# A change to a kernel

A Trainium2 kernel in raw Bass. Each change is traced through the code before it is run; then its result is given, and at the end why.

## The inputs

The reference program's inputs, by name, type and shape:

~~~text
x: float32 [2, 1024, 256]
ctx_1024: float32 [2, 64, 256]
g_xattn: float32 [1]
g_ffn: float32 [1]
L0_xattn_Wq: float32 [256, 16, 64]
L0_xattn_bq: float32 [16, 64]
L0_xattn_Wk: float32 [256, 16, 64]
L0_xattn_bk: float32 [16, 64]
L0_xattn_Wv: float32 [256, 16, 64]
L0_xattn_bv: float32 [16, 64]
L0_xattn_Wo: float32 [16, 64, 256]
L0_xattn_bo: float32 [256]
L0_ffn_W_gate_router: float32 [256, 8]
L0_ffn_expert_bias: float32 [8]
L0_ffn_Wg: float32 [8, 256, 192]
L0_ffn_Wu: float32 [8, 256, 192]
L0_ffn_Wd: float32 [8, 192, 256]
L0_ffn_Wg_s: float32 [256, 192]
L0_ffn_Wu_s: float32 [256, 192]
L0_ffn_Wd_s: float32 [192, 256]
~~~

## The kernel

This version passes the check below. Parts that the changes do not touch are left out, as marked.

~~~python
from contextlib import ExitStack
import concourse.bass as bass
from concourse import mybir
F32 = mybir.dt.float32
F32R = mybir.dt.float32r
I32 = mybir.dt.int32
ALU = mybir.AluOpType
ACT = mybir.ActivationFunctionType
AX_X = mybir.AxisListType.X
P = 128
B, SEQ, D = 2, 1024, 256
KV = 64
H, DH = 16, 64
HP = H // 2
HK = H * KV
KC = D // P
E, F = 8, 192
FH = F // 2
TOKENS = B * SEQ
T = TOKENS // P
TB = SEQ // P
TOPK = 2
SLOT_TILES = (TOKENS * TOPK + E * (P - 1)) // P
Q = SLOT_TILES + 1
RING = 4
LN_EPS = 1e-5
ROUTE_EPS = 1e-20
FAR = 8192.0
BIG = 3.0e38
def flamingo_layer(nc, x, ctx_kv, g_xattn, g_ffn, Wq, bq, Wk, bk, Wv, bv, Wo, bo,
                   W_router, expert_bias, Wg, Wu, Wd, Wg_s, Wu_s, Wd_s, out):
    stack = ExitStack()
    with stack:
        def sb(name, shape, dt=F32):
            return stack.enter_context(nc.sbuf_tensor(name, shape, dt))
        def sem(name):
            return stack.enter_context(nc.semaphore(name))
        x_sb = sb("x_sb", [P, T, D])
# ... lines 39 to 49 left out
        bo_row = sb("bo_row", [P, D])
        gates = sb("gates", [P, 2])
        tgate = sb("tgate", [P, 2])
        half_tgf = sb("half_tgf", [P, 1])
# ... lines 54 to 60 left out
        xnT_hi = [sb(f"xnT_hi{q}", [P, KC, P], F32R) for q in range(2)]
        xnT_lo = [sb(f"xnT_lo{q}", [P, KC, P], F32R) for q in range(2)]
        prob = [sb(f"prob{q}", [P, HK]) for q in range(2)]
        row_max = sb("row_max", [P, H])
        row_sum = sb("row_sum", [P, H])
        row_inv = sb("row_inv", [P, H])
        pT_hi = sb("pT_hi", [P, HP, P], F32R)
        pT_lo = sb("pT_lo", [P, HP, P], F32R)
# ... lines 69 to 80 left out
        tanh_g = sb("tanh_g", [P, F])
# ... lines 82 to 127 left out
        y_sb = [sb(f"y_sb{k}", [P, D]) for k in range(RING)]
        exp_neg = sb("exp_neg", [P, T, E])
        fold = ExitStack()
        def fb(name, shape, dt=F32):
            return fold.enter_context(nc.sbuf_tensor(name, shape, dt))
# ... lines 133 to 156 left out
        bank = [stack.enter_context(nc.psum_tensor(f"bank{i}", [P, 512], F32)) for i in range(2, 8)]
        scores_ps = stack.enter_context(nc.psum_tensor("scores_ps", [P, HK], F32))
        pT_ps = bank[0:2]
        att_ps, xT_ps, h_ps, hy_ps = bank[2], bank[3], bank[4], bank[5]
# ... lines 161 to 167 left out
        xn2_dram = nc.dram_tensor("xn2_dram", [TOKENS, D], F32, kind="Internal").ap()
        routed_dram = nc.dram_tensor("routed_dram", [TOPK * TOKENS, D], F32, kind="Internal").ap()
# ... lines 170 to 228 left out
        xn_done = sem("xn_done")
        xb_done = sem("xb_done")
        xT_done = sem("xT_done")
        xT_hi_done = sem("xT_hi_done")
        xT_lo_done = sem("xT_lo_done")
        scores_done = sem("scores_done")
        max_done = sem("max_done")
        sub_done = sem("sub_done")
        exp_done = sem("exp_done")
# ... lines 238 to 240 left out
        pT_done = sem("pT_done")
        pT_hi_done = sem("pT_hi_done")
        pT_lo_done = sem("pT_lo_done")
# ... lines 244 to 248 left out
        xn2_done = sem("xn2_done")
# ... lines 250 to 253 left out
        h_done = sem("h_done")
        logit_done = sem("logit_done")
        tanh_done = sem("tanh_done")
        gact_done = sem("gact_done")
        hid_done = sem("hid_done")
        hT_done = sem("hT_done")
        hT_hi_done = sem("hT_hi_done")
        hT_lo_done = sem("hT_lo_done")
        y_done = sem("y_done")
        yadd_done = sem("yadd_done")
        raw_loaded = [sem("raw_loaded0"), sem("raw_loaded1")]
        w_hi_done = sem("w_hi_done")
        w_lo_done = sem("w_lo_done")
        out_stored = sem("out_stored")
        NG = 2
        GC = HP // NG
        def token_loop(eng, step):
            for t in range(-3, 4):
                step(t, t % 2, None)
            with eng.Fori(0, E // 2) as i:
                for k in range(2):
                    step(4 + 2 * i + k, k, i)
            for t in range(4 + E, T + 2):
                step(t, t % 2, None)
        def expert_loop(eng, step):
            turns = (SLOT_TILES - 3 - 2 * RING) // RING
            for j in range(-3, 2 * RING):
                step(j, j % RING, None)
            with eng.Fori(0, turns) as i:
                for k in range(RING):
                    step(RING * (i + 2) + k, k, i)
            for j in range(RING * (turns + 2), SLOT_TILES + 2):
                step(j, j % RING, None)
        def in_tiles(j):
            return not isinstance(j, int) or 0 <= j < SLOT_TILES
        def scatter_wait(eng, d, kd, k, i):
            if i is None:
                after(eng, scattered[kd], 16 * (d // RING))
            else:
                eng.wait_ge(scattered[kd], 16 * (i + (1 if k == 0 else 2)))
        def inside(t):
            return not isinstance(t, int) or 0 <= t < T
        def after(eng, s, n):
            if not isinstance(n, int) or n > 0:
                eng.wait_ge(s, n)
        def store(sp, c):
            b, t = c // (TB // 2), 2 * c % TB
            sp.dma_start(out[b, t * P:(t + 2) * P, :].rearrange("(t p) d -> p t d", p=P),
                         x_sb[:, 2 * c:2 * c + 2, :]).then_inc(out_stored, 16)
        block = stack.enter_context(nc.Block())
        @block.sync
        def _(sp):
# ... lines 306 to 310 left out
            sp.dma_start(Wq_sb[:, :, :], Wq.rearrange("(k p) h f -> p k (h f)", p=P)).then_inc(ld_q, 16)
            sp.dma_start(x_sb[:, 0:TB, :], x[0].rearrange("(t p) d -> p t d", p=P)).then_inc(ld_x[0], 16)
            sp.dma_start(Wv_sb[:, :, :], Wv.rearrange("(k p) h f -> p k (h f)", p=P)).then_inc(ld_vo, 16)
            sp.dma_start(Wo_sb[:, :, :], Wo.rearrange("(c p) f d -> (p f) c d", p=2)).then_inc(ld_vo, 16)
# ... lines 315 to 321 left out
            def step(t, q, i):
                if i is not None:
                    e = 2 * i + q
                    sp.wait_ge(xb_done, t + 1)
                    for half, W in enumerate((Wg, Wu)):
                        sp.dma_start(raw_w[q][:, :, half * F:(half + 1) * F],
                                     W[bass.ds(e, 1), :, :].rearrange("o (k p) f -> p (o k) f", p=P)).then_inc(raw_loaded[q], 16)
                if isinstance(t, int) and T - 4 <= t < T:
                    n = t - (T - 4)
                    if n < 2:
                        sp.wait_ge(w_lo_done, E)
                    else:
                        sp.wait_ge(wd_lo_done, n - 1)
                    sp.dma_start(raw_d[n % 2][:, :, :],
                                 Wd[2 * n:2 * n + 2].rearrange("e (k p) d -> p (e k) d", p=FH)).then_inc(ld_d[n % 2], 16)
                w = t - 1
                if inside(w):
                    sp.wait_ge(xn2_done, w + 1)
                    sp.dma_start(xn2_dram[bass.ds(w * P, P), :], xn2[1 - q][:, :]).then_inc(xn2_stored[1 - q], 16)
# ... lines 341 to 357 left out
        def _(pool):
# ... lines 359 to 395 left out
            pool.wait_ge(mv1_done, T)
            nc.gpsimd.tensor_scalar(ve1[:, :], mv1[:, :, 1], LN_EPS, None, ALU.add).then_inc(ln1_step, 1)
            pool.wait_ge(ln1_step, 1)
            nc.gpsimd.tensor_tensor(rstd1[:, :], ve1[:, :], minus_half[:, :], ALU.pow).then_inc(ln1_step, 1)
            pool.wait_ge(ln1_step, 2)
            nc.gpsimd.tensor_tensor(shift1[:, :], mv1[:, :, 0], rstd1[:, :], ALU.mult).then_inc(ln1_step, 1)
            pool.wait_ge(ln1_step, 3)
            nc.gpsimd.tensor_scalar(shift1[:, :], shift1[:, :], -1.0, None, ALU.mult).then_inc(ln1_step, 1)
            pool.wait_ge(ln1_step, 4)
            pool.wait_ge(ld_misc, 64)
            def step(t, q, i):
                w, m, u = t - 1, t + 1, t + 1
                if inside(w):
                    pool.wait_ge(mv2_done, w + 1)
                    after(pool, xn2_done, w)
                    nc.gpsimd.tensor_tensor(ve2[:, :], mv2[:, 1:2], eps_col[:, :], ALU.add).then_inc(ln2_step, 1)
                    nc.gpsimd.tensor_tensor(neg_mean2[:, :], mv2[:, 0:1], minus_one[:, :], ALU.mult).then_inc(ln2_step, 1)
                    pool.wait_ge(ln2_step, 4 * w + 1)
                    nc.gpsimd.tensor_tensor(rstd2[:, :], ve2[:, :], minus_half[:, 0:1], ALU.pow).then_inc(ln2_step, 1)
                    pool.wait_ge(ln2_step, 4 * w + 3)
                    nc.gpsimd.tensor_tensor(shift2[:, :], neg_mean2[:, :], rstd2[:, :], ALU.mult).then_inc(ln2_step, 1)
                if inside(u):
                    pool.wait_ge(xn_done, u + 1)
                    nc.gpsimd.tensor_tensor(x_sb[:, bass.ds(u, 1), :], x_sb[:, bass.ds(u, 1), :], bo_row[:, :],
                                            ALU.add).then_inc(xb_done, 1)
                if inside(m):
                    pool.wait_ge(inv_done, m + 1)
                    pr = prob[1 - q][:, :].rearrange("p (h k) -> p h k", k=KV)
                    nc.gpsimd.tensor_tensor(pr, pr, row_inv[:, :].unsqueeze(2).to_broadcast([P, H, KV]),
                                            ALU.mult).then_inc(norm_done, 1)
                if i is not None:
                    e = 2 * i + q
                    pool.wait_ge(w_hi_done, e + 1)
                    nc.gpsimd.tensor_tensor(W_lo[:, bass.ds(KC * e, KC), :], raw_w[q],
                                            W_hi[:, bass.ds(KC * e, KC), :].bitcast(F32), ALU.subtract).then_inc(w_lo_done, 1)
                if isinstance(t, int) and T - 2 <= t < T + 2:
                    n = t - (T - 2)
                    part = slice(4 * n, 4 * n + 4)
                    pool.wait_ge(wd_hi_done, n + 1)
                    nc.gpsimd.tensor_tensor(Wd_lo[:, part, :], raw_d[n % 2][:, :, :],
                                            Wd_hi[:, part, :].bitcast(F32), ALU.subtract).then_inc(wd_lo_done, 1)
            token_loop(pool, step)
            def hold():
                pool.sem_inc(pool_held, 1)
            for q in range(2):
                pool.wait_ge(xn2_stored[q], 16 * (T // 2))
            def expert_step(j, k, i):
                n, s = j + 3, j - 2
                kn, ks = (k + 3) % RING, (k - 2) % RING
                if in_tiles(n):
                    after(pool, gT_done, j)
                    pool.wait_ge(gat_idx_done, n + 1)
                    hold()
                    nc.gpsimd.indirect_dma_start(xg[kn][:, :], None, xn2_dram[:, :],
                                                 bass.IndirectOffsetOnAxis(ap=gat_idx[kn][:, 0:1], axis=0)).then_inc(gathered[kn], 16)
                if in_tiles(s):
                    pool.wait_ge(sct_idx_done, s + 1)
                    pool.wait_ge(ycopy_done, s + 1)
                    hold()
                    nc.gpsimd.indirect_dma_start(routed_dram[:, :], bass.IndirectOffsetOnAxis(ap=sct_idx[ks][:, 0:1], axis=0),
                                                 y_sb[ks][:, :], None, bounds_check=TOPK * TOKENS - 1,
                                                 oob_is_err=False).then_inc(scattered[ks], 16)
            expert_loop(pool, expert_step)
        @block.scalar
        def _(act):
            act.wait_ge(ld_misc, 64)
            nc.scalar.activation(tgate[:, :], gates[:, :], ACT.Tanh).then_inc(gates_done, 1)
            act.wait_ge(gates_done, 1)
            nc.scalar.activation(bo_row[:, :], bo_row[:, :], ACT.Copy, scale=tgate[:, 0:1]).then_inc(gates_done, 1)
            nc.scalar.activation(half_tgf[:, :], tgate[:, 1:2], ACT.Copy, scale=0.5).then_inc(gates_done, 1)
            for j in range(HP // 2):
                act.wait_ge(wqT_ps, j + 1)
                nc.scalar.activation(WqT[:, 2 * j:2 * j + 2, :], bank[j][:, :].rearrange("p (c d) -> p c d", c=2),
                                     ACT.Copy).then_inc(wqT_done, 1)
            j = 0
            for kc in range(KC):
                for g in range(NG):
                    for p in range(2):
                        act.wait_ge(A_ps, j + 1)
                        nc.scalar.activation(A_out(A_hi, kc, g, p), A_in(fold_bank(bank, scores_ps, j)),
                                             ACT.Copy).then_inc(A_hi_done, 1)
                        j += 1
            j = 0
            for g in range(NG):
                for p in range(2):
                    act.wait_ge(sbias_ps, j + 1)
                    nc.scalar.activation(S_out(score_bias, g, p, 0), S_in(fold_bank(bank, scores_ps, j), 0),
                                         ACT.Copy).then_inc(sbias_hi, 1)
                    j += 1
            for j in range(2 * HP):
                c, p = j // 2, j % 2
                act.wait_ge(B_ps, j + 1)
                nc.scalar.activation(B_hi[64 * p:64 * p + 64, :, c, :],
                                     fold_bank(bank, scores_ps, j)[64 * p:64 * p + 64, :].rearrange("p (b d) -> p b d", b=B),
                                     ACT.Copy, scale=tgate[64 * p:64 * p + 64, 0:1]).then_inc(B_hi_done, 1)
            act.wait_ge(ld_sh, 64)
            nc.scalar.activation(Wsh_hi[:, :, :], raw_sh[:, :, :], ACT.Copy).then_inc(wsh_hi_done, 1)
            nc.scalar.activation(Wds_hi[:, :, :], raw_ds[:, :, :], ACT.Copy).then_inc(wsh_hi_done, 1)
            act.wait_ge(const_route, 10)
            nc.scalar.activation(upper[:, :], upper_f[:, :], ACT.Copy).then_inc(mask_done, 1)
            act.wait_ge(ln1_step, 4)
            def step(t, q, i):
                u, v, m, w, n = t + 2, t - 2, t + 1, t - 1, t + 3
                if inside(t):
                    for h in range(2):
                        act.wait_ge(pT_done, 2 * t + h + 1)
                        if h == 0:
                            after(act, att_done, t)
                        nc.scalar.activation(pT_hi[:, 4 * h:4 * h + 4, :],
                                             pT_ps[h][:, :].rearrange("p (c s) -> p c s", c=4),
                                             ACT.Copy).then_inc(pT_hi_done, 1)
                if inside(u):
                    act.wait_ge(xT_done, u + 1)
                    after(act, scores_done, u - 1)
                    nc.scalar.activation(xnT_hi[q][:, :, :], xT_ps[:, 0:D].rearrange("p (k s) -> p k s", k=KC),
                                         ACT.Copy).then_inc(xT_hi_done, 1)
                if inside(n):
                    after(act, xT_done, n - 1)
                    nc.scalar.activation(xn[1 - q][:, :], x_sb[:, bass.ds(n, 1), :], ACT.Identity,
                                         scale=rstd1[:, bass.ds(n, 1)], bias=shift1[:, bass.ds(n, 1)]).then_inc(xn_done, 1)
                if inside(w):
                    after(act, x2T_done, w - 1)
                    if isinstance(w, int):
                        after(act, xn2_stored[1 - q], 16 * (w // 2))
                    else:
                        act.wait_ge(xn2_stored[1 - q], 8 * (w - (1 - q)))
                    act.wait_ge(ln2_step, 4 * w + 4)
                    nc.scalar.activation(xn2[1 - q][:, :], x_sb[:, bass.ds(w, 1), :], ACT.Identity,
                                         scale=rstd2[:, 0:1], bias=shift2[:, 0:1]).then_inc(xn2_done, 1)
                if inside(v):
                    act.wait_ge(h_done, v + 1)
                    nc.scalar.activation(exp_neg[:, bass.ds(v, 1), :], h_ps[:, 2 * F:2 * F + E], ACT.Exp,
                                         scale=-1.0).then_inc(logit_done, 1)
                    after(act, gact_done, v)
                    nc.scalar.activation(tanh_g[:, :], h_ps[:, 0:F], ACT.Tanh, scale=0.5).then_inc(tanh_done, 1)
                if inside(m):
                    act.wait_ge(sub_done, m + 1)
                    nc.scalar.activation(prob[1 - q][:, :], prob[1 - q][:, :], ACT.Exp).then_inc(exp_done, 1)
                if inside(v):
                    act.wait_ge(hT_done, v + 1)
                    after(act, y_done, v)
                    nc.scalar.activation(hT_hi[:, :, :], hy_ps[0:FH, 0:2 * P].rearrange("p (k s) -> p k s", k=2),
                                         ACT.Copy).then_inc(hT_hi_done, 1)
                if inside(w):
                    act.wait_ge(x2T_done, w + 1)
                    after(act, h_done, w - 1)
                    nc.scalar.activation(xn2T_hi[1 - q][:, :, :], xT_ps[:, 0:D].rearrange("p (k s) -> p k s", k=KC),
                                         ACT.Copy).then_inc(x2T_hi_done, 1)
                if i is not None:
                    act.wait_ge(raw_loaded[q], 32 * (i + 1))
                    nc.scalar.activation(W_hi[:, bass.ds(KC * (2 * i + q), KC), :], raw_w[q], ACT.Copy).then_inc(w_hi_done, 1)
                if isinstance(t, int) and T - 2 <= t < T + 2:
                    n = t - (T - 2)
                    part = slice(4 * n, 4 * n + 4)
                    act.wait_ge(ld_d[n % 2], 16 * (n // 2 + 1))
                    act.wait_ge(scores_done, T)
                    nc.scalar.activation(Wd_hi[:, part, :], raw_d[n % 2][:, :, :], ACT.Copy).then_inc(wd_hi_done, 1)
            token_loop(act, step)
            def expert_step(j, k, i):
                n, d = j + 1, j - 1
                if in_tiles(n):
                    act.wait_ge(gT_done, n + 1)
                    after(act, eh_done, n - 1)
                    nc.scalar.activation(xnT_hi[(k + 1) % 2][:, :, :],
                                         gT_ps[(k + 1) % 2][:, 0:D].rearrange("p (k s) -> p k s", k=KC),
                                         ACT.Copy).then_inc(gT_hi_done, 1)
                if in_tiles(d):
                    act.wait_ge(ehT_done, d + 1)
                    after(act, ey_done, d)
                    nc.scalar.activation(hT_hi[:, :, :], ehT_ps[(k + 1) % 2][0:FH, 0:2 * P].rearrange("p (k s) -> p k s", k=2),
                                         ACT.Copy).then_inc(ehT_hi_done, 1)
                if in_tiles(j):
                    act.wait_ge(eh_done, j + 1)
                    after(act, ehid_done, j)
                    nc.scalar.activation(gate_act[:, :], eh_ps[k % 2][:, 0:F], ACT.Silu).then_inc(esilu_done, 1)
            expert_loop(act, expert_step)
        @block.vector
        def _(dve):
# ... lines 574 to 582 left out
            for kc in range(KC):
                for g in range(NG):
                    for p in range(2):
                        dve.wait_ge(A_hi_done, j + 1)
                        nc.vector.tensor_tensor(A_out(A_lo, kc, g, p), A_in(fold_bank(bank, scores_ps, j)),
                                                A_out(A_hi, kc, g, p).bitcast(F32), ALU.subtract).then_inc(A_done, 1)
                        j += 1
            j = 0
            for g in range(NG):
                for p in range(2):
                    dve.wait_ge(sbias_hi, j + 1)
                    nc.vector.tensor_tensor(S_out(score_bias, g, p, 32), S_in(fold_bank(bank, scores_ps, j), 32),
                                            S_out(score_bias, g, p, 32).bitcast(F32), ALU.subtract).then_inc(sbias_done, 1)
                    j += 1
            for t in range(T):
                if t % TB == 0:
                    dve.wait_ge(ld_x[t // TB], 16)
                nc.vector.bn_stats(stats1[:, t, :], x_sb[:, t, :]).then_inc(stats1_done, 1)
            for t in range(T):
                dve.wait_ge(stats1_done, t + 1)
                nc.vector.bn_aggr(mv1[:, t, :], stats1[:, t, :]).then_inc(mv1_done, 1)
            for c in range(HP):
                dve.wait_ge(kv_ps, NG + c // GC + 1)
                nc.vector.tensor_scalar(vT[:, c, :], bank[4 + c // GC][:, (c % GC) * P:(c % GC + 1) * P],
                                        bias_cols[:, 2 * HP + c:2 * HP + c + 1], None, ALU.add).then_inc(kv_done, 1)
            for j in range(2 * HP):
                c, p = j // 2, j % 2
                rows = slice(64 * p, 64 * p + 64)
                dve.wait_ge(B_hi_done, j + 1)
                nc.vector.scalar_tensor_tensor(out=B_lo[rows, :, c, :],
                                               in0=fold_bank(bank, scores_ps, j)[rows, :].rearrange("p (b d) -> p b d", b=B),
                                               scalar=tgate[rows, 0:1], in1=B_hi[rows, :, c, :].bitcast(F32),
                                               op0=ALU.mult, op1=ALU.subtract).then_inc(B_done, 1)
            dve.wait_ge(wsh_hi_done, 1)
            nc.vector.tensor_tensor(Wsh_lo[:, :, :], raw_sh[:, :, :], Wsh_hi[:, :, :].bitcast(F32),
                                    ALU.subtract).then_inc(wsh_done, 1)
            dve.wait_ge(wsh_hi_done, 2)
            nc.vector.tensor_tensor(Wds_lo[:, :, :], raw_ds[:, :, :], Wds_hi[:, :, :].bitcast(F32),
                                    ALU.subtract).then_inc(wsh_done, 1)
            def step(t, q, i):
                u, v, m, w = t + 2, t - 2, t + 1, t - 1
                if inside(m):
                    dve.wait_ge(scores_done, m + 1)
                    after(dve, sub_done, m)
                    sc = scores_ps[:, :].rearrange("p (h k) -> p h k", k=KV)
                    nc.vector.tensor_reduce(row_max[:, :], sc, AX_X, ALU.max).then_inc(max_done, 1)
                    dve.wait_ge(max_done, m + 1)
                    after(dve, pT_done, 2 * m - 2)
                    nc.vector.tensor_tensor(prob[1 - q][:, :].rearrange("p (h k) -> p h k", k=KV), sc,
                                            row_max[:, :].unsqueeze(2).to_broadcast([P, H, KV]),
                                            ALU.subtract).then_inc(sub_done, 1)
                if inside(u):
                    dve.wait_ge(xT_hi_done, u + 1)
                    nc.vector.tensor_tensor(xnT_lo[q][:, :, :], xT_ps[:, 0:D].rearrange("p (k s) -> p k s", k=KC),
                                            xnT_hi[q][:, :, :].bitcast(F32), ALU.subtract).then_inc(xT_lo_done, 1)
                if inside(t):
                    for h in range(2):
                        dve.wait_ge(pT_hi_done, 2 * t + h + 1)
                        nc.vector.tensor_tensor(pT_lo[:, 4 * h:4 * h + 4, :],
                                                pT_ps[h][:, :].rearrange("p (c s) -> p c s", c=4),
                                                pT_hi[:, 4 * h:4 * h + 4, :].bitcast(F32),
                                                ALU.subtract).then_inc(pT_lo_done, 1)
                if inside(m):
                    dve.wait_ge(exp_done, m + 1)
                    after(dve, inv_done, m)
                    nc.vector.tensor_reduce(row_sum[:, :], prob[1 - q][:, :].rearrange("p (h k) -> p h k", k=KV),
                                            AX_X, ALU.add).then_inc(sum_done, 1)
                    dve.wait_ge(sum_done, m + 1)
                    after(dve, norm_done, m)
                    nc.vector.reciprocal(row_inv[:, :], row_sum[:, :]).then_inc(inv_done, 1)
                if inside(v):
                    dve.wait_ge(tanh_done, v + 1)
                    after(dve, hid_done, v)
                    nc.vector.scalar_tensor_tensor(out=gate_act[:, :], in0=tanh_g[:, :], scalar=1.0, in1=h_ps[:, 0:F],
                                                   op0=ALU.add, op1=ALU.mult).then_inc(gact_done, 1)
                    dve.wait_ge(gact_done, v + 1)
                    after(dve, hT_done, v)
                    nc.vector.tensor_tensor(hid[:, :], gate_act[:, :], h_ps[:, F:2 * F], ALU.mult).then_inc(hid_done, 1)
                    dve.wait_ge(hT_hi_done, v + 1)
                    nc.vector.tensor_tensor(hT_lo[:, :, :], hy_ps[0:FH, 0:2 * P].rearrange("p (k s) -> p k s", k=2),
                                            hT_hi[:, :, :].bitcast(F32), ALU.subtract).then_inc(hT_lo_done, 1)
                if inside(w):
                    dve.wait_ge(x2T_hi_done, w + 1)
                    nc.vector.tensor_tensor(xn2T_lo[1 - q][:, :, :], xT_ps[:, 0:D].rearrange("p (k s) -> p k s", k=KC),
                                            xn2T_hi[1 - q][:, :, :].bitcast(F32), ALU.subtract).then_inc(x2T_lo_done, 1)
                if inside(t):
                    dve.wait_ge(att_done, t + 1)
                    dve.wait_ge(xb_done, t + 1)
                    nc.vector.tensor_tensor(x_sb[:, bass.ds(t, 1), :], att_ps[:, 0:D], x_sb[:, bass.ds(t, 1), :],
                                            ALU.add).then_inc(x2_done, 1)
                    dve.wait_ge(x2_done, t + 1)
                    after(dve, mv2_done, t)
                    carry_waits()
                    nc.vector.bn_stats(stats2[:, :], x_sb[:, bass.ds(t, 1), :]).then_inc(stats2_done, 1)
                    dve.wait_ge(stats2_done, t + 1)
                    after(dve, ln2_step, 4 * t)
                    carry_waits()
                    nc.vector.bn_aggr(mv2[:, :], stats2[:, :]).then_inc(mv2_done, 1)
                if inside(v):
                    dve.wait_ge(y_done, v + 1)
                    dve.wait_ge(xn2_done, v + 1)
                    nc.vector.scalar_tensor_tensor(out=x_sb[:, bass.ds(v, 1), :], in0=hy_ps[:, 0:D],
                                                   scalar=half_tgf[:, 0:1], in1=x_sb[:, bass.ds(v, 1), :],
                                                   op0=ALU.mult, op1=ALU.add).then_inc(yadd_done, 1)
            def carry_waits():
                nc.vector.tensor_copy(carrier[:, :], ident[:, 0:1])
            dve.wait_ge(gates_done, 3)
            dve.wait_ge(const_step, 5)
            token_loop(dve, step)
            steps = [0]
            def chain(ins):
                steps[0] += 1
                ins.then_inc(route_step, 1)
                dve.wait_ge(route_step, steps[0])
            def over_t(ap):
                return ap.unsqueeze(1).to_broadcast([P, T, E])
            def over_e(ap):
                return ap.unsqueeze(2).to_broadcast([P, T, E])
            dve.wait_ge(logit_done, T)
            dve.wait_ge(const_route, 10)
            dve.wait_ge(ld_misc, 64)
# ... lines 704 to 717 left out
            nc.vector.tensor_reduce(mask_sum[:, :], mask[:, :, :].bitcast(F32).rearrange("p t e -> p e t"),
                                    AX_X, ALU.add).then_inc(mask_done, 1)
            nc.vector.tensor_scalar(not_after[:, :, :], not_after[:, :, :], 0.0, None, ALU.is_le)
            for k in range(TOPK):
# ... lines 722 to 748 left out
            for n in range(TOPK * T):
                nc.vector.tensor_scalar(onehot_p[:, n, :], iota_p[:, :], slot_p[:, n:n + 1], None, ALU.is_equal)
                nc.vector.tensor_scalar(onehot_q[:, n, :], iota_q[:, :], slot_q[:, n:n + 1], pair_row[:, n:n + 1],
                                        ALU.is_equal, ALU.mult).then_inc(onehot_done, 1)
            chain(nc.vector.tensor_tensor(tile_cmp[:, :, :], iota_q[0:1, :].unsqueeze(2).to_broadcast([1, Q, E]),
                                          end_f[0:1, :].unsqueeze(1).to_broadcast([1, Q, E]), ALU.is_ge))
            chain(nc.vector.tensor_reduce(tile_e[:, :], tile_cmp[:, :, :], AX_X, ALU.add))
            nc.vector.tensor_scalar(tile_row[:, :], tile_e[:, :], float(E - 1), float(KC), ALU.min,
                                    ALU.mult).then_inc(tile_row_done, 1)
            dve.wait_ge(table_ps_done, 1)
            chain(nc.vector.tensor_copy(table[:, :], table_ps))
            chain(nc.vector.tensor_scalar(src_i[:, :], table[:, :], -1.0, 0.0, ALU.add, ALU.max))
            nc.vector.tensor_scalar(src_i[:, :], src_i[:, :], TOKENS - 1, None, ALU.bitwise_and).then_inc(src_done, 1)
            chain(nc.vector.tensor_scalar(pad_far[:, :], table[:, :], 0.0, FAR, ALU.is_equal, ALU.mult))
            nc.vector.scalar_tensor_tensor(out=dst_i[:, :], in0=table[:, :], scalar=-1.0, in1=pad_far[:, :],
                                           op0=ALU.add, op1=ALU.add).then_inc(dst_done, 1)
            dve.wait_ge(src_done, 1)
            dve.wait_ge(dst_done, 1)
            def expert_step(j, k, i):
                n, d, g = j + 1, j - 1, j + 3
                kd, kg, kx = (k - 1) % RING, (k + 3) % RING, (k + 1) % 2
                if in_tiles(g):
                    if i is None:
                        after(dve, gathered[kg], 16 * (g // RING))
                    else:
                        dve.wait_ge(gathered[kg], 16 * (i + (2 if k == 0 else 3)))
                    nc.vector.tensor_copy(gat_idx[kg][:, :], src_i[:, bass.ds(g, 1)]).then_inc(gat_idx_done, 1)
                if in_tiles(n):
                    dve.wait_ge(gT_hi_done, n + 1)
                    nc.vector.tensor_tensor(xnT_lo[kx][:, :, :], gT_ps[kx][:, 0:D].rearrange("p (k s) -> p k s", k=KC),
                                            xnT_hi[kx][:, :, :].bitcast(F32), ALU.subtract).then_inc(gT_lo_done, 1)
                if in_tiles(d):
                    dve.wait_ge(ehT_hi_done, d + 1)
                    nc.vector.tensor_tensor(hT_lo[:, :, :], ehT_ps[kx][0:FH, 0:2 * P].rearrange("p (k s) -> p k s", k=2),
                                            hT_hi[:, :, :].bitcast(F32), ALU.subtract).then_inc(ehT_lo_done, 1)
                if in_tiles(j):
                    dve.wait_ge(esilu_done, j + 1)
                    after(dve, ehT_done, j)
                    nc.vector.tensor_tensor(hid[:, :], gate_act[:, :], eh_ps[k % 2][:, F:2 * F], ALU.mult).then_inc(ehid_done, 1)
                if in_tiles(d):
                    scatter_wait(dve, d, kd, k, i)
                    nc.vector.tensor_copy(sct_idx[kd][:, :], dst_i[:, bass.ds(d, 1)]).then_inc(sct_idx_done, 1)
                    dve.wait_ge(ey_done, d + 1)
                    nc.vector.tensor_copy(y_sb[kd][:, :], ey_ps[kx][:, 0:D]).then_inc(ycopy_done, 1)
            expert_loop(dve, expert_step)
            for c in range(T // 2):
                dve.wait_ge(routed_loaded[c % 2], 32 * (c // 2 + 1))
                for k in range(TOPK):
                    for h in range(2):
# ... lines 798 to 800 left out
                        nc.vector.scalar_tensor_tensor(out=x_sb[:, t, :], in0=routed_in[c % 2][:, 2 * k + h, :],
                                                       scalar=weight[k][:, t:t + 1], in1=x_sb[:, t, :],
                                                       op0=ALU.mult, op1=ALU.add).then_inc(add_step, 1)
        @block.tensor
        def _(pe):
# ... lines 806 to 811 left out
            def project(W_sb):
                for g in range(NG):
                    for c in range(g * GC, (g + 1) * GC):
                        for k in range(KC):
                            mm = nc.tensor.matmul(bank[4 + g][:, (c % GC) * P:(c % GC + 1) * P],
                                                  W_sb[:, k, c * P:(c + 1) * P], ctxT[:, k, :],
                                                  start=(k == 0), stop=(k == KC - 1))
                    mm.then_inc(kv_ps, 1)
# ... lines 820 to 868 left out
            def split_product(out_ap, a_hi, a_lo, b_hi, b_lo, first, last):
                nc.tensor.matmul(out_ap, a_hi, b_hi, start=first, stop=False)
                nc.tensor.matmul(out_ap, a_hi, b_lo, start=False, stop=False)
                return nc.tensor.matmul(out_ap, a_lo, b_hi, start=False, stop=last)
            def step(t, q, i):
                u, v, w = t + 2, t - 2, t - 1
                if inside(t):
                    pe.wait_ge(norm_done, t + 1)
                    for h in range(2):
                        after(pe, pT_lo_done, 2 * t - 1 + h)
                        for c in range(4):
                            mm = nc.tensor.transpose(pT_ps[h][:, c * P:(c + 1) * P],
                                                     prob[q][:, (4 * h + c) * P:(4 * h + c + 1) * P], ident[:, :])
                        mm.then_inc(pT_done, 1)
                if inside(u):
                    pe.wait_ge(xn_done, u + 1)
                    after(pe, xT_lo_done, u)
                    after(pe, x2T_lo_done, t - 1)
# ... lines 887 to 889 left out
                if inside(v):
# ... lines 891 to 893 left out
                    for k in range(KC):
                        mm = split_product(h_ps[:, 0:2 * F + E], xn2T_hi[q][:, k, :], xn2T_lo[q][:, k, :],
                                           Wsh_hi[:, k, :], Wsh_lo[:, k, :], k == 0, k == KC - 1)
                    mm.then_inc(h_done, 1)
                if inside(u):
                    pe.wait_ge(xT_lo_done, u + 1)
                    after(pe, sub_done, u)
                    b = u // TB
                    for half in range(2):
                        cols = slice(half * 512, half * 512 + 512)
                        acc = scores_ps[:, cols]
                        nc.tensor.matmul(acc, pick_rows[:, :], score_bias[:, bass.ds(b, 1), cols], start=True, stop=False)
                        for k in range(KC):
                            mm = split_product(acc, xnT_hi[q][:, k, :], xnT_lo[q][:, k, :],
                                               A_hi[:, bass.ds(b, 1), k, cols], A_lo[:, bass.ds(b, 1), k, cols],
                                               False, k == KC - 1)
                    mm.then_inc(scores_done, 1)
                if inside(v):
                    pe.wait_ge(hid_done, v + 1)
                    after(pe, yadd_done, v)
                    for k in range(2):
                        mm = nc.tensor.transpose(hy_ps[0:FH, k * P:(k + 1) * P], hid[:, k * FH:(k + 1) * FH], ident[:, :])
                    mm.then_inc(hT_done, 1)
                if inside(w):
                    pe.wait_ge(xn2_done, w + 1)
                    if isinstance(t, int):
                        pe.wait_ge(xT_lo_done, min(t + 3, T))
                    else:
                        pe.wait_ge(xT_lo_done, t + 3)
                    for k in range(KC):
                        mm = nc.tensor.transpose(xT_ps[:, k * P:(k + 1) * P], xn2[1 - q][:, k * P:(k + 1) * P], ident[:, :])
                    mm.then_inc(x2T_done, 1)
                if inside(t):
                    after(pe, x2_done, t)
                    b = t // TB
                    for c in range(HP):
                        if c % 4 == 0:
                            pe.wait_ge(pT_lo_done, 2 * t + c // 4 + 1)
                        mm = split_product(att_ps[:, 0:D], pT_hi[:, c, :], pT_lo[:, c, :],
                                           B_hi[:, bass.ds(b, 1), c, :], B_lo[:, bass.ds(b, 1), c, :],
                                           c == 0, c == HP - 1)
                    mm.then_inc(att_done, 1)
                if inside(v):
                    pe.wait_ge(hT_lo_done, v + 1)
                    for k in range(2):
                        mm = split_product(hy_ps[:, 0:D], hT_hi[:, k, :], hT_lo[:, k, :],
                                           Wds_hi[:, k, :], Wds_lo[:, k, :], k == 0, k == 1)
                    mm.then_inc(y_done, 1)
            token_loop(pe, step)
            pe.wait_ge(mask_done, 2)
            pe.wait_ge(route_step, 14 + 1)
            pe.wait_ge(hid_done, T)
            pe.wait_ge(yadd_done, T)
            flat = mask[:, :, :].rearrange("p t e -> p (t e)")
            nc.tensor.matmul(count_ps, ones_r[:, :].bitcast(F32), mask_sum[:, :], start=True, stop=True)
            nc.tensor.matmul(bank[4][:, 0:T * E], upper[:, :], flat, start=True, stop=False, skip_group_check=True)
            for d in range(1, T):
                mm = nc.tensor.matmul(bank[4][:, d * E:T * E], ones_r[:, :], flat[:, 0:(T - d) * E],
                                      start=False, stop=(d == T - 1), skip_group_check=True)
            mm.then_inc(rank_ps_done, 1)
            pe.wait_ge(x2T_lo_done, T)
            for n in range(TOPK * T):
# ... lines 956 to 963 left out
            def expert_step(j, k, i):
                n, d = j + 1, j - 1
                kn, kx = (k + 1) % RING, (k + 1) % 2
                if in_tiles(n):
                    if i is None:
                        pe.wait_ge(gathered[kn], 16 * (n // RING + 1))
                    else:
                        pe.wait_ge(gathered[kn], 16 * (i + (4 if k == RING - 1 else 3)))
                    after(pe, gT_lo_done, n - 1)
                    for c in range(KC):
                        mm = nc.tensor.transpose(gT_ps[kx][:, c * P:(c + 1) * P], xg[kn][:, c * P:(c + 1) * P], ident[:, :])
                    mm.then_inc(gT_done, 1)
                if in_tiles(d):
                    pe.wait_ge(ehid_done, d + 1)
                    after(pe, ehT_lo_done, d - 1)
                    for c in range(2):
                        mm = nc.tensor.transpose(ehT_ps[kx][0:FH, c * P:(c + 1) * P], hid[:, c * FH:(c + 1) * FH], ident[:, :])
                    mm.then_inc(ehT_done, 1)
                if in_tiles(j):
                    row = pe.value_load(tile_row[0:1, bass.ds(j, 1)], min_val=0, max_val=KC * (E - 1))
                    pe.wait_ge(gT_lo_done, j + 1)
                    after(pe, ehid_done, j - 1)
                    for c in range(KC):
                        mm = split_product(eh_ps[k % 2][:, 0:2 * F], xnT_hi[k % 2][:, c, :], xnT_lo[k % 2][:, c, :],
                                           W_hi[:, bass.ds(row + c, 1), :], W_lo[:, bass.ds(row + c, 1), :],
                                           c == 0, c == KC - 1)
                    mm.then_inc(eh_done, 1)
                if in_tiles(d):
                    row = pe.value_load(tile_row[0:1, bass.ds(d, 1)], min_val=0, max_val=KC * (E - 1))
                    pe.wait_ge(ehT_lo_done, d + 1)
                    after(pe, ycopy_done, d - 1)
                    for c in range(2):
                        mm = split_product(ey_ps[kx][:, 0:D], hT_hi[:, c, :], hT_lo[:, c, :],
                                           Wd_hi[:, bass.ds(row + c, 1), :], Wd_lo[:, bass.ds(row + c, 1), :],
                                           c == 0, c == 1)
                    mm.then_inc(ey_done, 1)
            expert_loop(pe, expert_step)
def fold_bank(bank, scores_ps, j):
    j = j % 8
    return bank[j][:, :] if j < 6 else scores_ps[:, (j - 6) * 512:(j - 5) * 512]
def A_out(A, kc, g, p):
    return A[:, :, kc, :].rearrange("q b (c p k) -> q b c p k", p=2, k=KV)[:, :, 4 * g:4 * g + 4, p, :]
def A_in(ps):
    return ps.rearrange("q (c b k) -> q b c k", c=4, b=B)
def S_out(R, g, p, row):
    rows = slice(row, 64)
    return R[rows, :, :].rearrange("q b (c p k) -> q b c p k", p=2, k=KV)[:, :, 4 * g:4 * g + 4, p, :]
def S_in(ps, row):
    return ps[row:64, :].rearrange("q (c b k) -> q b c k", c=4, b=B)
_INS = ['x', 'ctx_1024', 'g_xattn', 'g_ffn', 'L0_xattn_Wq', 'L0_xattn_bq', 'L0_xattn_Wk', 'L0_xattn_bk',
        'L0_xattn_Wv', 'L0_xattn_bv', 'L0_xattn_Wo', 'L0_xattn_bo', 'L0_ffn_W_gate_router', 'L0_ffn_expert_bias',
        'L0_ffn_Wg', 'L0_ffn_Wu', 'L0_ffn_Wd', 'L0_ffn_Wg_s', 'L0_ffn_Wu_s', 'L0_ffn_Wd_s']
def kernel(**inputs):
# ... lines 1017 to 1022 left out
    for name in _INS:
        a = _np.ascontiguousarray(inputs[name])
        arrays[f"in_{name}_dram"] = a
        args.append(nc.dram_tensor(f"in_{name}_dram", a.shape, _mybir.dt.from_np(a.dtype), kind="ExternalInput").ap())
    args.append(nc.dram_tensor("out_dram", (B, SEQ, D), F32, kind="ExternalOutput").ap())
# ... lines 1028 to 1031 left out
~~~

## The check

Each version is built for the chip and then run in the instruction-level simulator with its race detector on. The run must end, and the outputs must be finite and agree with the reference within bounds. A version can fail by a data race, a semaphore race, a deadlock, NaN or inf, wrong values, a read of memory that it has not written, or a refusal by the build. The simulator fills memory that was never written with NaN and refuses most reads of bytes that still belong to an earlier tile.

## Change 1, to the kernel above

~~~diff
--- before.py
+++ after.py
@@ -260,6 +260,7 @@
         hT_hi_done = sem("hT_hi_done")
         hT_lo_done = sem("hT_lo_done")
         y_done = sem("y_done")
+        yscale_done = sem("yscale_done")
         yadd_done = sem("yadd_done")
         raw_loaded = [sem("raw_loaded0"), sem("raw_loaded1")]
         w_hi_done = sem("w_hi_done")
@@ -273,7 +274,7 @@
             with eng.Fori(0, E // 2) as i:
                 for k in range(2):
                     step(4 + 2 * i + k, k, i)
-            for t in range(4 + E, T + 2):
+            for t in range(4 + E, T + 3):
                 step(t, t % 2, None)
         def expert_loop(eng, step):
             turns = (SLOT_TILES - 3 - 2 * RING) // RING
@@ -404,7 +405,11 @@
             pool.wait_ge(ln1_step, 4)
             pool.wait_ge(ld_misc, 64)
             def step(t, q, i):
-                w, m, u = t - 1, t + 1, t + 1
+                w, m, u, z = t - 1, t + 1, t + 2, t - 3
+                if inside(u):
+                    pool.wait_ge(xn_done, u + 1)
+                    nc.gpsimd.tensor_tensor(x_sb[:, bass.ds(u, 1), :], x_sb[:, bass.ds(u, 1), :], bo_row[:, :],
+                                            ALU.add).then_inc(xb_done, 1)
                 if inside(w):
                     pool.wait_ge(mv2_done, w + 1)
                     after(pool, xn2_done, w)
@@ -414,15 +419,16 @@
                     nc.gpsimd.tensor_tensor(rstd2[:, :], ve2[:, :], minus_half[:, 0:1], ALU.pow).then_inc(ln2_step, 1)
                     pool.wait_ge(ln2_step, 4 * w + 3)
                     nc.gpsimd.tensor_tensor(shift2[:, :], neg_mean2[:, :], rstd2[:, :], ALU.mult).then_inc(ln2_step, 1)
-                if inside(u):
-                    pool.wait_ge(xn_done, u + 1)
-                    nc.gpsimd.tensor_tensor(x_sb[:, bass.ds(u, 1), :], x_sb[:, bass.ds(u, 1), :], bo_row[:, :],
-                                            ALU.add).then_inc(xb_done, 1)
                 if inside(m):
                     pool.wait_ge(inv_done, m + 1)
                     pr = prob[1 - q][:, :].rearrange("p (h k) -> p h k", k=KV)
                     nc.gpsimd.tensor_tensor(pr, pr, row_inv[:, :].unsqueeze(2).to_broadcast([P, H, KV]),
                                             ALU.mult).then_inc(norm_done, 1)
+                if inside(z):
+                    pool.wait_ge(yscale_done, z + 1)
+                    pool.wait_ge(xn2_done, z + 1)
+                    nc.gpsimd.tensor_tensor(x_sb[:, bass.ds(z, 1), :], y_sb[1 - q][:, :], x_sb[:, bass.ds(z, 1), :],
+                                            ALU.add).then_inc(yadd_done, 1)
                 if i is not None:
                     e = 2 * i + q
                     pool.wait_ge(w_hi_done, e + 1)
@@ -495,7 +501,10 @@
             nc.scalar.activation(upper[:, :], upper_f[:, :], ACT.Copy).then_inc(mask_done, 1)
             act.wait_ge(ln1_step, 4)
             def step(t, q, i):
-                u, v, m, w, n = t + 2, t - 2, t + 1, t - 1, t + 3
+                u, v, m, w, n, z = t + 2, t - 2, t + 1, t - 1, t + 3, t - 3
+                if inside(m):
+                    act.wait_ge(sub_done, m + 1)
+                    nc.scalar.activation(prob[1 - q][:, :], prob[1 - q][:, :], ACT.Exp).then_inc(exp_done, 1)
                 if inside(t):
                     for h in range(2):
                         act.wait_ge(pT_done, 2 * t + h + 1)
@@ -513,6 +522,17 @@
                     after(act, xT_done, n - 1)
                     nc.scalar.activation(xn[1 - q][:, :], x_sb[:, bass.ds(n, 1), :], ACT.Identity,
                                          scale=rstd1[:, bass.ds(n, 1)], bias=shift1[:, bass.ds(n, 1)]).then_inc(xn_done, 1)
+                if inside(z):
+                    act.wait_ge(y_done, z + 1)
+                    after(act, yadd_done, z - 1)
+                    nc.scalar.activation(y_sb[1 - q][:, :], hy_ps[:, 0:D], ACT.Copy,
+                                         scale=half_tgf[:, 0:1]).then_inc(yscale_done, 1)
+                if inside(v):
+                    act.wait_ge(h_done, v + 1)
+                    after(act, gact_done, v)
+                    nc.scalar.activation(tanh_g[:, :], h_ps[:, 0:F], ACT.Tanh, scale=0.5).then_inc(tanh_done, 1)
+                    nc.scalar.activation(exp_neg[:, bass.ds(v, 1), :], h_ps[:, 2 * F:2 * F + E], ACT.Exp,
+                                         scale=-1.0).then_inc(logit_done, 1)
                 if inside(w):
                     after(act, x2T_done, w - 1)
                     if isinstance(w, int):
@@ -522,15 +542,6 @@
                     act.wait_ge(ln2_step, 4 * w + 4)
                     nc.scalar.activation(xn2[1 - q][:, :], x_sb[:, bass.ds(w, 1), :], ACT.Identity,
                                          scale=rstd2[:, 0:1], bias=shift2[:, 0:1]).then_inc(xn2_done, 1)
-                if inside(v):
-                    act.wait_ge(h_done, v + 1)
-                    nc.scalar.activation(exp_neg[:, bass.ds(v, 1), :], h_ps[:, 2 * F:2 * F + E], ACT.Exp,
-                                         scale=-1.0).then_inc(logit_done, 1)
-                    after(act, gact_done, v)
-                    nc.scalar.activation(tanh_g[:, :], h_ps[:, 0:F], ACT.Tanh, scale=0.5).then_inc(tanh_done, 1)
-                if inside(m):
-                    act.wait_ge(sub_done, m + 1)
-                    nc.scalar.activation(prob[1 - q][:, :], prob[1 - q][:, :], ACT.Exp).then_inc(exp_done, 1)
                 if inside(v):
                     act.wait_ge(hT_done, v + 1)
                     after(act, y_done, v)
@@ -621,27 +632,11 @@
                                     ALU.subtract).then_inc(wsh_done, 1)
             def step(t, q, i):
                 u, v, m, w = t + 2, t - 2, t + 1, t - 1
-                if inside(m):
-                    dve.wait_ge(scores_done, m + 1)
-                    after(dve, sub_done, m)
-                    sc = scores_ps[:, :].rearrange("p (h k) -> p h k", k=KV)
-                    nc.vector.tensor_reduce(row_max[:, :], sc, AX_X, ALU.max).then_inc(max_done, 1)
-                    dve.wait_ge(max_done, m + 1)
-                    after(dve, pT_done, 2 * m - 2)
-                    nc.vector.tensor_tensor(prob[1 - q][:, :].rearrange("p (h k) -> p h k", k=KV), sc,
-                                            row_max[:, :].unsqueeze(2).to_broadcast([P, H, KV]),
-                                            ALU.subtract).then_inc(sub_done, 1)
-                if inside(u):
-                    dve.wait_ge(xT_hi_done, u + 1)
-                    nc.vector.tensor_tensor(xnT_lo[q][:, :, :], xT_ps[:, 0:D].rearrange("p (k s) -> p k s", k=KC),
-                                            xnT_hi[q][:, :, :].bitcast(F32), ALU.subtract).then_inc(xT_lo_done, 1)
-                if inside(t):
-                    for h in range(2):
-                        dve.wait_ge(pT_hi_done, 2 * t + h + 1)
-                        nc.vector.tensor_tensor(pT_lo[:, 4 * h:4 * h + 4, :],
-                                                pT_ps[h][:, :].rearrange("p (c s) -> p c s", c=4),
-                                                pT_hi[:, 4 * h:4 * h + 4, :].bitcast(F32),
-                                                ALU.subtract).then_inc(pT_lo_done, 1)
+                sc = scores_ps[:, :].rearrange("p (h k) -> p h k", k=KV)
+                def pT_low(h):
+                    dve.wait_ge(pT_hi_done, 2 * t + h + 1)
+                    nc.vector.tensor_tensor(pT_lo[:, 4 * h:4 * h + 4, :], pT_ps[h][:, :].rearrange("p (c s) -> p c s", c=4),
+                                            pT_hi[:, 4 * h:4 * h + 4, :].bitcast(F32), ALU.subtract).then_inc(pT_lo_done, 1)
                 if inside(m):
                     dve.wait_ge(exp_done, m + 1)
                     after(dve, inv_done, m)
@@ -650,6 +645,14 @@
                     dve.wait_ge(sum_done, m + 1)
                     after(dve, norm_done, m)
                     nc.vector.reciprocal(row_inv[:, :], row_sum[:, :]).then_inc(inv_done, 1)
+                if inside(t):
+                    pT_low(0)
+                if inside(u):
+                    dve.wait_ge(xT_hi_done, u + 1)
+                    nc.vector.tensor_tensor(xnT_lo[q][:, :, :], xT_ps[:, 0:D].rearrange("p (k s) -> p k s", k=KC),
+                                            xnT_hi[q][:, :, :].bitcast(F32), ALU.subtract).then_inc(xT_lo_done, 1)
+                if inside(t):
+                    pT_low(1)
                 if inside(v):
                     dve.wait_ge(tanh_done, v + 1)
                     after(dve, hid_done, v)
@@ -658,6 +661,11 @@
                     dve.wait_ge(gact_done, v + 1)
                     after(dve, hT_done, v)
                     nc.vector.tensor_tensor(hid[:, :], gate_act[:, :], h_ps[:, F:2 * F], ALU.mult).then_inc(hid_done, 1)
+                if inside(u):
+                    dve.wait_ge(scores_done, u + 1)
+                    after(dve, sub_done, u)
+                    nc.vector.tensor_reduce(row_max[:, :], sc, AX_X, ALU.max).then_inc(max_done, 1)
+                if inside(v):
                     dve.wait_ge(hT_hi_done, v + 1)
                     nc.vector.tensor_tensor(hT_lo[:, :, :], hy_ps[0:FH, 0:2 * P].rearrange("p (k s) -> p k s", k=2),
                                             hT_hi[:, :, :].bitcast(F32), ALU.subtract).then_inc(hT_lo_done, 1)
@@ -665,6 +673,12 @@
                     dve.wait_ge(x2T_hi_done, w + 1)
                     nc.vector.tensor_tensor(xn2T_lo[1 - q][:, :, :], xT_ps[:, 0:D].rearrange("p (k s) -> p k s", k=KC),
                                             xn2T_hi[1 - q][:, :, :].bitcast(F32), ALU.subtract).then_inc(x2T_lo_done, 1)
+                if inside(u):
+                    dve.wait_ge(max_done, u + 1)
+                    after(dve, pT_done, 2 * t + 2)
+                    nc.vector.tensor_tensor(prob[q][:, :].rearrange("p (h k) -> p h k", k=KV), sc,
+                                            row_max[:, :].unsqueeze(2).to_broadcast([P, H, KV]),
+                                            ALU.subtract).then_inc(sub_done, 1)
                 if inside(t):
                     dve.wait_ge(att_done, t + 1)
                     dve.wait_ge(xb_done, t + 1)
@@ -678,12 +692,6 @@
                     after(dve, ln2_step, 4 * t)
                     carry_waits()
                     nc.vector.bn_aggr(mv2[:, :], stats2[:, :]).then_inc(mv2_done, 1)
-                if inside(v):
-                    dve.wait_ge(y_done, v + 1)
-                    dve.wait_ge(xn2_done, v + 1)
-                    nc.vector.scalar_tensor_tensor(out=x_sb[:, bass.ds(v, 1), :], in0=hy_ps[:, 0:D],
-                                                   scalar=half_tgf[:, 0:1], in1=x_sb[:, bass.ds(v, 1), :],
-                                                   op0=ALU.mult, op1=ALU.add).then_inc(yadd_done, 1)
             def carry_waits():
                 nc.vector.tensor_copy(carrier[:, :], ident[:, 0:1])
             dve.wait_ge(gates_done, 3)
@@ -764,6 +772,7 @@
                                            op0=ALU.add, op1=ALU.add).then_inc(dst_done, 1)
             dve.wait_ge(src_done, 1)
             dve.wait_ge(dst_done, 1)
+            dve.wait_ge(yadd_done, T)
             def expert_step(j, k, i):
                 n, d, g = j + 1, j - 1, j + 3
                 kd, kg, kx = (k - 1) % RING, (k + 3) % RING, (k + 1) % 2
@@ -910,7 +919,7 @@
                     mm.then_inc(scores_done, 1)
                 if inside(v):
                     pe.wait_ge(hid_done, v + 1)
-                    after(pe, yadd_done, v)
+                    after(pe, yscale_done, v)
                     for k in range(2):
                         mm = nc.tensor.transpose(hy_ps[0:FH, k * P:(k + 1) * P], hid[:, k * FH:(k + 1) * FH], ident[:, :])
                     mm.then_inc(hT_done, 1)
@@ -943,7 +952,7 @@
             pe.wait_ge(mask_done, 2)
             pe.wait_ge(route_step, 14 + 1)
             pe.wait_ge(hid_done, T)
-            pe.wait_ge(yadd_done, T)
+            pe.wait_ge(yscale_done, T)
             flat = mask[:, :, :].rearrange("p t e -> p (t e)")
             nc.tensor.matmul(count_ps, ones_r[:, :].bitcast(F32), mask_sum[:, :], start=True, stop=True)
             nc.tensor.matmul(bank[4][:, 0:T * E], upper[:, :], flat, start=True, stop=False, skip_group_check=True)
~~~

### Trace

1. Hunks in order.
- New semaphore `yscale_done`.
- `token_loop` tail runs to `T + 3`, so t reaches 18.
- Pool: `xb_done` add moves to u=t+2 and goes first. A new add for z=t-3 reads `y_sb[1 - q]` and `x_sb`, and increments `yadd_done`.
- ACT: Exp on `prob` goes first. A new scaled Copy takes `hy_ps` to `y_sb[1 - q]`. The `h_ps` block moves before `xn2`, and inside it Tanh now precedes the `exp_neg` Exp.
- DVE: max and subtract move to u=t+2. The `pT_lo` halves surround `xT_lo`. The old y add is gone. A wait `yadd_done, T` stands before the expert loop.
- PE: two `yadd_done` waits become `yscale_done`.

2. Do the loop bounds cover z? T=16. z=0 falls at t=3, z=1..8 in the Fori (t=4..11), and z=9..15 at t=12..18. In the Fori q=t%2, so z has parity 1-q. The count is 16 increments each of `yscale_done` and `yadd_done`. At t=18 the printed u, v, w, m are all 16 or more, so nothing else printed runs. Closed by `range(4 + E, T + 3)`.

3. Is `y_sb[0:2]` safe?
- ACT at z waits `y_done` z+1 and `yadd_done` z-1. For z=2 that is 1, so tile 0 has been read from slot 0. For z=15 it is 14, so tile 13 has been read from slot 1.
- Pool waits `yscale_done` z+1 before reading, so the bytes are written first. Pool's operands are all SBUF; ACT performs the PSUM read.
- The expert loop's first `y_sb` write follows `dve.wait_ge(yadd_done, T)`. That same wait precedes the final DVE adds to `x_sb`.
Closed.

4. Is `hy_ps` overwritten too early? At step t, PE transposes tile v=t-2 after `yscale_done` v, which means tile t-3 has been copied. ACT copies z=t-3 before it reaches `hT_hi` for v, so the wait is also reachable. The y product waits on `hT_lo_done`, which followed `hT_hi_done`. After the loop PE waits `yscale_done, T`. Closed.

5. Is the `x_sb` update ordered? Pool's bias add at u waits `xn_done` u+1, so the ACT read is complete; the first statistics finished under `mv1_done, T`. DVE's x2 add waits `xb_done` t+1. The z add waits `xn2_done` z+1, hence x2, the statistics and the normalising read have finished. Closed.

6. SP also uses `xb_done` to protect `raw_w[q]`. At t=6 (e=2) it waits `xb_done` 7, formerly met in Pool step 5. Now u=6 is in Pool step 4, ahead of that step's `W_lo` for e=0, which still reads `raw_w[0]`. Can the load overwrite it?
- In SP step 5, SP already waited `xn2_done` 5, for tile 4.
- ACT produces that in step 5, after its step 4 `W_hi`, and only after `ln2_step` 20.
- Pool raises `ln2_step` to 20 in step 5, after the step 4 `W_lo`. Each Q7 core serves its own partitions in instruction order, and completion needs all eight cores, so the earlier read has finished.
The same chain holds at t=11. Closed by `sp.wait_ge(xn2_done, w + 1)`. Where `raw_w` is placed is left out.

7. Softmax, first trips.
- t=-2: DVE waits `scores_done` 1, takes the max and subtracts into `prob[0]`; `after(dve, pT_done, -2)` emits nothing.
- t=-1: ACT Exp waits `sub_done` 1, then sum, reciprocal and Pool normalisation follow. DVE subtracts tile 1 into `prob[1]`.
- t=0: PE waits `norm_done` 1 and transposes. DVE subtracts tile 2 into `prob[0]` after `pT_done` 2.
- t=4: the tile 6 write waits `pT_done` 10. Last, t=13: tile 15 waits `pT_done` 28.
`row_max` is guarded by `sub_done` u, and PE's next scores by the same semaphore. `row_sum` and `row_inv` keep `inv_done` m and `norm_done` m. Closed.

8. Could the new order deadlock? Step t:
- ACT Exp(m) uses the subtract from step t-1; DVE sum follows, while PE transposes a tile normalised in step t-1.
- `xT_hi`, `xT_lo` and PE scores(u) follow. The copy for z needs y from step t-1.
- PE h(v) feeds Tanh, DVE gact and hid, then PE hT. ACT `xn2(w)` needs Pool ln2(w), which needs `mv2` from DVE step t-1.
- `hT_hi`, then `hT_lo`; `x2T_hi`, then `x2T_lo`; subtract(u); att, x2 and the statistics. `mv2(t)` waits ln2(t-1), already passed by Pool.
- At t=14, SP waits `wd_lo_done` 1. Pool step 14 needs ACT's first `Wd_hi`, whose load SP issued at t=12.
No cycle appears among the printed waits. PE lines 887 to 889 and 891 to 893 are left out.

9. `h_ps` lifetime: could PE overwrite the router columns before the later Exp reads them? PE reaches h(v) in step t after waiting in step t-1 for `xn2_done` of tile t-2. ACT step t-1 runs `exp_neg` for t-3 before that `xn2`. After the loop, `route_step` 15 lies behind DVE's `logit_done, T`. The overwrite is ordered.

10. Are the readers of `h_ps` ordered against each other? `h_ps` is `bank[4]`, [P, 512] fp32, which is 2048 bytes, exactly one bank. Columns 0:192 are gate, 192:384 up and 384:392 router. ACT now issues:
`nc.scalar.activation(tanh_g[:, :], h_ps[:, 0:F], ...).then_inc(tanh_done, 1)`
and then
`nc.scalar.activation(exp_neg[...], h_ps[:, 2 * F:2 * F + E], ACT.Exp, ...).then_inc(logit_done, 1)`.
DVE waits only `tanh_done` v+1, then `gact_done` v+1, and reads `h_ps[:, 0:F]` and `h_ps[:, F:2 * F]`. For v=0 at t=2, `tanh_done` 1 releases DVE exactly when ACT can start Exp on the same bank and all four quadrants. `logit_done` is not waited on by DVE until after its token loop. Formerly Exp preceded Tanh on ACT's FIFO, so `tanh_done` covered both reads.

11. Do disjoint columns or read-only access excuse this? The Trainium skill's PSUM page says ScalarE and VectorE reading one bank and quadrant together collide, reads against reads and disjoint columns included. With no wait between them, step 10 is a PSUM bank conflict. It recurs at v=1 through v=15.

12. Remaining bank sharing: `pT_ps[h]`, `xT_ps` and `hy_ps` are each read by ACT, then by DVE behind the hi semaphore. The new `hy_ps` copy has only PE as neighbour, guarded on both sides. `scores_ps` is read by DVE alone in the token loop.

13. Weighing: buffers, counts and progress close. The one open place is the swapped Tanh and Exp, which leaves ACT's router read unordered with DVE's gate read in bank 4. It is met first at t=2. The values could still be right if the detector ignored two readers, which is the main doubt. The forecast is a bank conflict reported as a data race.

Verdict before the run: it fails with a data race (chance of passing: 24 in 100).

### Result

The version failed with a data race.

~~~text
PsumBankConflict: PSUM bank conflict (core 0): DVE READ(bank6) and the earlier Activation READ(bank6) both use PSUM bank 4, partitions 0-31, and nothing orders them: the earlier instruction is Activation instruction #63 and engine DVE is only synchronized with Activation instructions through #62.
Prior Instruction I-802 : ACT Activation out=[dt.float32@exp_neg_set:[[128, 128], [1, 8]]] in=[dt.float32@bank6_set+384:[[512, 128], [1, 8]], 0, -1, 0] func=ActivationFunctionType.Exp  update:S[logit_done]++1
Current Instruction I-1550 : DVE TensorScalarPtr wait:S[tanh_done]>=1 out=[dt.float32@gate_act_set:[[192, 128], [1, 192]]] in=[dt.float32@tanh_g_set:[[192, 128], [1, 192]], 1, dt.float32@bank6_set:[[512, 128], [1, 192]]] op0=AluOpType.add reverse0=False op1=AluOpType.mult reverse1=False apply_transpose=False is_tensor_scalar_addr=False is_scalar_tensor_tensor=True is_tensor_tensor_scan=False negate_second_output=False  update:S[gact_done]++1
~~~

## Trying a fix

Step 10 found this fault: the message's Activation #63 is the `exp_neg` Exp, #62 the Tanh whose `tanh_done` releases DVE's I-1550 on `bank6`, PSUM bank 4. The Exp must again precede the Tanh, so `tanh_done` covers both reads without another wait.

~~~diff
--- before.py
+++ after.py
@@ -530,8 +530,8 @@
                 if inside(v):
                     act.wait_ge(h_done, v + 1)
+                    nc.scalar.activation(exp_neg[:, bass.ds(v, 1), :], h_ps[:, 2 * F:2 * F + E], ACT.Exp,
+                                         scale=-1.0).then_inc(logit_done, 1)
                     after(act, gact_done, v)
                     nc.scalar.activation(tanh_g[:, :], h_ps[:, 0:F], ACT.Tanh, scale=0.5).then_inc(tanh_done, 1)
-                    nc.scalar.activation(exp_neg[:, bass.ds(v, 1), :], h_ps[:, 2 * F:2 * F + E], ACT.Exp,
-                                         scale=-1.0).then_inc(logit_done, 1)
                 if inside(w):
                     after(act, x2T_done, w - 1)
~~~

With Exp ahead of Tanh on ACT's in-order queue, `tanh_done` v+1 covers both reads of `h_ps` before DVE starts, for every v. The block keeps its new place before `xn2`, and no wait, count or buffer is added. A second fault could still show in the moved softmax or the `hy_ps` hand-over through `y_sb`, but their printed waits close; the left-out PE lines remain the doubt. A pass is likely. Chance of passing: 88 in 100.

The patched version passed the check.

The run confirms that the swapped order of Exp and Tanh was the fault; the patched version was not run on a chip. The patch cures it: `tanh_done` now comes from the later of ACT's two reads. It gives up Tanh's place ahead of Exp. "Must again precede" is too strong: the swap could stay if DVE waited `logit_done` v+1 before the gate product, in place of `tanh_done` v+1 or besides it.

## Why change 1 failed

The deciding rule is the PSUM page's: two engines on one bank and quadrant can collide unless something orders them, reads against reads included. In the passing kernel ACT's in-order queue protected these lines, since the semaphore that released DVE came from the later of the two reads. A chip would be exposed too: the page reports error status 1004 and wrong data when ScalarE and VectorE reads overlap. This kernel on a chip is not run.

The trace in hindsight. The forecast was right. Steps 10 and 11 decided it, with the right pair, tile and cause.

Step 10 is false in "DVE waits only `tanh_done` v+1, then `gact_done` v+1": for v above 0 it also waits `hid_done` v and `hT_done` v. Neither covers the Exp of tile v.



Step 13's doubt whether two readers count is settled by the message. The patched version's pass supports the closures of steps 2 to 8 in the simulator; steps 6 and 8 touched left-out lines. Step 9 concerns the later Exp, which the patched version moves back before Tanh, so its pass does not test that order.

To carry over. When instructions of one engine that use the same PSUM bank and quadrant are swapped, check that the waits of another engine that uses them still cover every one of those instructions, even if all accesses are reads at disjoint columns.
